# A change to a kernel

A Trainium2 kernel in raw Bass. Each change is traced through the code before it is run; then its result is given, and at the end why.

## The inputs

From the reference program:

~~~python
kernel_name = 'mk_prb_d1_jaxref_r4_b26716'
_drawn_inputs = setup_inputs
def setup_inputs(seed: int=0):
    np.random.seed(seed)
    _w = jnp.asarray
    def _L0_attn_setup():
        import jax, jax.numpy as jnp
        import numpy as np
        import math
        D_MODEL = 512
        NUM_HEADS = 16
        HEAD_DIM = D_MODEL // NUM_HEADS
        key = jax.random.key(seed)
        k_x, k_wqkv, k_bqkv, k_wo, k_bo = jax.random.split(key, 5)
        B, S = (2, 512)
        scale = 1.0 / math.sqrt(D_MODEL)
        return {'x': jax.random.normal(k_x, (B, S, D_MODEL), dtype=jnp.float32), 'w_qkv': jax.random.normal(k_wqkv, (3 * D_MODEL, D_MODEL), dtype=jnp.float32) * scale, 'b_qkv': jax.random.normal(k_bqkv, (3 * D_MODEL,), dtype=jnp.float32) * 0.01, 'w_out': jax.random.normal(k_wo, (D_MODEL, D_MODEL), dtype=jnp.float32) * scale, 'b_out': jax.random.normal(k_bo, (D_MODEL,), dtype=jnp.float32) * 0.01}
    _L0_attn_in = _L0_attn_setup()
    def _L0_ffn_setup():
        import jax, jax.numpy as jnp
        import numpy as np
        HIDDEN = 512
        INTER = 1408
        B, S = (2, 512)
        def _ternary(key, shape):
            return jax.random.randint(key, shape, -1, 2).astype(jnp.float32)
        key = jax.random.key(seed)
        ks = jax.random.split(key, 7)
        x = jax.random.normal(ks[0], (B, S, HIDDEN), dtype=jnp.float32)
        gate_w = _ternary(ks[1], (INTER, HIDDEN))
        up_w = _ternary(ks[2], (INTER, HIDDEN))
        down_w = _ternary(ks[3], (HIDDEN, INTER))
        gate_s = jax.random.uniform(ks[4], (INTER,), minval=0.01, maxval=0.1, dtype=jnp.float32)
        up_s = jax.random.uniform(ks[5], (INTER,), minval=0.01, maxval=0.1, dtype=jnp.float32)
        down_s = jax.random.uniform(ks[6], (HIDDEN,), minval=0.01, maxval=0.1, dtype=jnp.float32)
        return {'x': x, 'gate_w': gate_w, 'up_w': up_w, 'down_w': down_w, 'gate_s': gate_s, 'up_s': up_s, 'down_s': down_s}
    _L0_ffn_in = _L0_ffn_setup()
    _d = {'L0_attn_x': _L0_attn_in['x'], 'L0_attn_w_qkv': _L0_attn_in['w_qkv'], 'L0_attn_b_qkv': _L0_attn_in['b_qkv'], 'L0_attn_w_out': _L0_attn_in['w_out'], 'L0_attn_b_out': _L0_attn_in['b_out'], 'L0_ffn_gate_w': _L0_ffn_in['gate_w'], 'L0_ffn_up_w': _L0_ffn_in['up_w'], 'L0_ffn_down_w': _L0_ffn_in['down_w'], 'L0_ffn_gate_s': _L0_ffn_in['gate_s'], 'L0_ffn_up_s': _L0_ffn_in['up_s'], 'L0_ffn_down_s': _L0_ffn_in['down_s']}
    _x0 = _d['L0_attn_x']
    _d['L0_attn_x'] = jax.random.normal(jax.random.fold_in(jax.random.key(seed), 1), (16, 512, 512), dtype=_x0.dtype)
    del _x0
    return _d
def setup_inputs(seed=0):
    import zlib
    import numpy as np
    out = dict(_drawn_inputs(seed))
    spreads = {}
    factors = {'L0_attn_b_qkv': 8.0, 'L0_attn_b_out': 8.0}
    for name, (base, spread) in spreads.items():
        noise = np.random.default_rng([zlib.crc32(name.encode()), seed]).standard_normal(out[name].shape)
        drawn = base * np.exp(spread * noise) if base else spread * noise
        out[name] = jnp.asarray(drawn.astype(out[name].dtype))
    for name, factor in factors.items():
        out[name] = (out[name] * factor).astype(out[name].dtype)
    return out
~~~

## The kernel

This version passes the check below. Parts that the changes do not touch are left out, as marked.

~~~python
from contextlib import ExitStack
import math
import concourse.bass as bass
from concourse import mybir
F32 = mybir.dt.float32
F16 = mybir.dt.float16
I32 = mybir.dt.int32
ALU = mybir.AluOpType
ACT = mybir.ActivationFunctionType
AX = mybir.AxisListType.X
ABSMAX = bass.bass_isa.ReduceOp.absmax
P = 128
B, S, D = 16, 512, 512
H, HD = 16, 32
FF = 1408
EPS = 1e-5
DC = D // P
TT = S // P
NT = FF // P
QK = 2 * D // P
E3 = 3 * D
HG = P // HD
KQ = 3 * HD
MROWS = 2
KS_ROWS = KQ + MROWS
MSCALE = 1024.0
BIGHALF = 32768.0
OW = 66
HSHIFT = 2.0 ** -7
# ... lines 30 to 36 stand in the diff
    qk_hi=QK, v_hi=TT, max_stored=H, exp_done=H, p_hi=H, o_lo_part=H, tanh_done=NT, h_hi=NT,
    attn_t_done=DC, x_t_done=DC,
    qk_lo=QK, v_biased=TT, v_lo=TT, block_max=4 * H, max_hi=H, max_lo=H, gated=NT, hidden=NT, h_lo=NT,
    o_recip=H, o_sum=H, o_norm=H, o_hi=H, o_lo=H,
# ... lines 41 to 60 stand in the diff
            return ctx.enter_context(nc.sbuf_tensor(name, shape, dt))
        weights = sb("weights", [P, 2 * (DC * (E3 + D + 2 * FF) + NT * D)], F16)
# ... lines 63 to 69 stand in the diff
        ident = sb("ident", [P, P], F16)
        big_ident = sb("big_ident", [P, P], F16)
        future = sb("future", [P, P], F16)
        bqk = sb("bqk", [P, QK])
        gs = sb("gs", [P, NT])
        us = sb("us", [P, NT])
        tanh_scale = sb("tanh_scale", [P, NT])
        h_scale = sb("h_scale", [P, NT])
# ... lines 78 to 81 left out
        cst = sb("cst", [P, 8])
# ... lines 83 to 89 left out
        minus_max = sb("minus_max", [P, TT])
        max_hl = sb("max_hl", [P, TT, 2], F16)
        o_lo_sb = sb("o_lo_sb", [P, TT, HD])
        o_tmp = sb("o_tmp", [P, TT, HD])
        l_recip = sb("l_recip", [P, TT])
        ps = ctx.enter_context(nc.psum_tensor("ps", [P, 8, 512], F32))
        ps_flat = ps[:, :, :].rearrange("p b n -> p (b n)")
# ... lines 97 to 99 left out
        o_ht = o_p + n_p
        o_oh = o_ht + n_h
        def area(offset, n):
            return arena[:, offset:offset + n]
        ks = area(o_ks, n_stack).rearrange("p (s n) -> p s n", s=H)
        qs = area(o_qs, n_stack).rearrange("p (s n) -> p s n", s=H)
        vv = area(o_vv, n_v).rearrange("p (k h w) -> p k h w", k=TT, h=H)
        p32 = [area(o_p + 2 * PW * i, 2 * PW).bitcast(F32) for i in range(2)]
        p32_blocks = [area(o_p + 2 * PW * i, 2 * 3 * 512).bitcast(F32)
                      .rearrange("p (a n) -> p a n", a=3)[:, :, 0:P] for i in range(2)]
# ... lines 110 to 116 stand in the diff
        res = area(o_vv, 2 * TT * D).bitcast(F32).rearrange("p (t n) -> p t n", t=TT)
        x_in = area(o_p, 2 * TT * D).bitcast(F32).rearrange("p (t n) -> p t n", t=TT)
        x_hl = area(o_p + 2 * TT * D, 2 * TT * D).rearrange("p (w t n) -> p w t n", w=2, t=TT)
        sizes = [DC * E3, DC * D, DC * FF, DC * FF, NT * D]
# ... lines 121 to 124 left out
        wqkv, wout, wgate, wup, wdown = [[wview(i, w, c) for w in range(2)]
                                         for i, c in enumerate([DC, DC, DC, DC, NT])]
# ... lines 127 to 130 left out
        sem = {n: ctx.enter_context(nc.semaphore(n)) for n in PER}
        weights_loaded = [ctx.enter_context(nc.semaphore(f"weights_loaded{i}")) for i in range(5)]
        smalls_loaded = ctx.enter_context(nc.semaphore("smalls_loaded"))
        matrix_max = ctx.enter_context(nc.semaphore("matrix_max"))
        max_reduced = ctx.enter_context(nc.semaphore("max_reduced"))
        scales_done = ctx.enter_context(nc.semaphore("scales_done"))
        w_hi_done = ctx.enter_context(nc.semaphore("w_hi_done"))
        w_lo_done = ctx.enter_context(nc.semaphore("w_lo_done"))
# ... lines 139 to 145 stand in the diff
        N_SCALES_ALL = 14
        N_CONSTS = 8
        @block.sync
        def _(sp):
# ... lines 150 to 156 left out
            ]):
                sp.dma_start(dst, src, allow_slow_non_contiguous=True).then_inc(smalls_loaded, 16)
            for i in PREP:
                if i == 4:
                    sp.wait_ge(w_lo_done, 1)
                sp.dma_start(staged[i].rearrange("p (c n) -> p c n", c=chunks[i]),
                             sources[i].rearrange("(c p) n -> p c n", p=P)).then_inc(weights_loaded[i], 16)
# ... lines 164 to 176 stand in the diff
                for t in range(TT):
                    sp.dma_start(res[:, t, :], x[b].rearrange("(t p) n -> p t n", p=P)[:, t, :])\
                      .then_inc(sem["res_loaded"], 16)
                for t in range(TT):
                    sp.wait_ge(sem["out_added"], at(b, "out_added", t + 1))
                    sp.dma_start(out[b].rearrange("(t p) n -> p t n", p=P)[:, t, :], res[:, t, :])\
                      .then_inc(sem["out_stored"], 16)
# ... lines 184 to 187 left out
            sp.wait_ge(sem["out_stored"], B * PER["out_stored"])
        @block.tensor
        def _(pe):
            def mm(o, l, r, start, stop):
                return nc.tensor.matmul(o, lhsT=l, rhs=r, start=start, stop=stop, skip_group_check=True)
# ... lines 193 to 209 left out
            gu_has_lo = pe.value_load(lo_flag[0:1, 0:1].bitcast(I32))
            down_has_lo = pe.value_load(lo_flag[0:1, 1:2].bitcast(I32))
            def three(o, wts, rhs_of, wsl, n):
                for k, (a, v) in enumerate([(0, 0), (1, 0), (0, 1)]):
# ... lines 214 to 250 stand in the diff
                    for n, (qts) in enumerate([(3,), (0, 2), (1,)]):
                        if n == 2 and s > 0:
                            pe.wait_ge(sem["exp_done"], at(b, "exp_done", s))
                        for qt in qts:
                            bank, col = AOFF[qt]
                            w = (qt + 1) * P
                            mm(ps[:, bank, col:col + w], qs[0:KQ, s, qt * P:(qt + 1) * P],
                               ks[0:KQ, s, 0:w], True, False)
                            last = mm(ps[:, bank, col + w - P:col + w], big_ident[:, :], future[:, :], False, True)
                        last.then_inc(sem["max_scores_ready"], 1)
                def max_rows(s):
                    pe.wait_ge(sem["max_lo"], at(b, "max_lo", s + 1))
                    for qt in range(TT):
                        last = mm(ps[0:MROWS, 3, qt * P:(qt + 1) * P], max_hl[:, qt, :], ident[:, :], True, True)
                    last.then_inc(sem["max_rows_ready"], 1)
                def scores(s):
                    pe.wait_ge(sem["max_stored"], at(b, "max_stored", s + 1))
                    for kt in (0, 1, 3, 2):
                        w = S - kt * P
                        last = mm(ps_flat[:, POFF[kt]:POFF[kt] + w], ks[0:KS_ROWS, s, kt * P:(kt + 1) * P],
# ... lines 271 to 277 stand in the diff
                    else:
                        pe.wait_ge(sem["o_sum"], at(b, "o_sum", s))
                    pe.wait_ge(sem["p_lo"], at(b, "p_lo", s + 1))
                    for qt in range(TT):
                        for kt in range(qt + 1):
                            cols = slice(POFF[kt] + (qt - kt) * P, POFF[kt] + (qt - kt + 1) * P)
                            mm(ps[:, 5, qt * OW:(qt + 1) * OW], ph[s % 2][:, cols], vv[:, kt, h, :], kt == 0, False)
# ... lines 285 to 328 stand in the diff
                    pe.wait_ge(sem["hidden"], at(b, "hidden", NT))
                    for c in range(DC):
                        for w in range(2):
                            for t in range(TT):
                                last = nc.tensor.transpose(
# ... lines 334 to 336 left out
                def project(t):
                    pe.wait_ge(sem["ffn_scaled"], at(b, "ffn_scaled", t + 1))
                    if t == 0:
                        pe.wait_ge(sem["attn_t_done"], at(b, "attn_t_done", DC))
                    toks = slice(t * P, (t + 1) * P)
                    for k, (a, v) in enumerate([(0, 0), (1, 0), (0, 1)]):
                        for c in range(DC):
# ... lines 344 to 353 stand in the diff
                if not last_row:
                    turn_x(b + 1)
                project(2)
# ... lines 357 to 362 left out
        def _(act):
            act.wait_ge(scales_done, N_SCALES)
            for n, i in enumerate(PREP):
                if i == 4:
                    act.wait_ge(scales_done, 2 * N_SCALES)
                nc.scalar.activation(weights[:, offs[i]:offs[i] + sizes[i]], staged[i], ACT.Copy,
                                     scale=inv[:, i:i + 1]).then_inc(w_hi_done, 1)
            act.wait_ge(scales_done, N_SCALES_ALL)
            def keep_x(b, first):
                if not first:
                    act.wait_ge(sem["up_ready"], at(b - 1, "up_ready", NT))
                for c in range(DC):
                    act.wait_ge(sem["x_turned"], at(b, "x_turned", c + 1))
                    nc.scalar.copy(x_t[:, c, :, :].rearrange("p w n -> p (w n)"),
# ... lines 377 to 432 stand in the diff
                        act.wait_ge(sem["scores_ready"], at(b, "scores_ready", H))
                    nc.scalar.copy(o_t[:, c, :, :].rearrange("p w n -> p (w n)"),
                                   ps[:, 4 + c, :].bitcast(F16)).then_inc(sem["attn_t_done"], 1)
                if not last_row:
# ... lines 437 to 442 left out
        def _(dve):
# ... lines 444 to 507 left out
                dve.wait_ge(sem["x_loaded"], at(b, "x_loaded", 16))
# ... lines 509 to 515 left out
            def normalise(b, t):
                dve.wait_ge(sem["ln_rstd"], at(b, "ln_rstd", 1))
                v.tensor_scalar(x_in[:, t, :], x_in[:, t, :], moments[:, t, 0:1], rstd[:, t:t + 1],
                                ALU.subtract, ALU.mult).then_inc(sem["ln_norm"], 1)
                dve.wait_ge(sem["ln_norm"], at(b, "ln_norm", t + 1))
                v.tensor_copy(x_hl[:, 0, t, :], x_in[:, t, :]).then_inc(sem["ln_hi"], 1)
                dve.wait_ge(sem["ln_hi"], at(b, "ln_hi", t + 1))
                v.tensor_tensor(x_hl[:, 1, t, :], x_in[:, t, :], x_hl[:, 0, t, :], ALU.subtract)\
                    .then_inc(sem["ln_lo"], 1)
            layernorm(0, True)
# ... lines 526 to 593 stand in the diff
                                           in1=ffn_out[:, t, :], op0=ALU.mult, op1=ALU.add)\
                        .then_inc(sem["both_added"], 1)
                    dve.wait_ge(sem["both_added"], at(b, "both_added", t + 1))
                    dve.wait_ge(sem["x_plus_bias"], at(b, "x_plus_bias", t + 1))
# ... lines 598 to 614 stand in the diff
                    combine(t)
            row(0, False)
            with dve.Fori(1, B - 1) as b:
                row(b, False)
            row(B - 1, True)
        @block.gpsimd
        def _(pool):
# ... lines 622 to 649 left out
                    pool.wait_ge(sem["out_stored"], at(b - 1, "out_stored", 16 * TT))
                edge = vv[:, :, :, HD:HD + 2].rearrange("p k h w -> p (k h) w")
                pool.wait_ge(sem["x_t_done"], at(b, "x_t_done", DC)).then_inc(wait_over["pool"], 1)
# ... lines 653 to 658 left out
                    g.tensor_tensor(pl[s % 2], p32[s % 2], ph[s % 2], ALU.subtract).then_inc(sem["p_lo"], 1)
# ... lines 660 to 663 left out
                        pool.wait_ge(sem["exp_done"], at(b, "exp_done", s + 1)).then_inc(wait_over["pool"], 1)
# ... lines 665 to 673 left out
                    pool.wait_ge(sem["res_loaded"], at(b, "res_loaded", 16 * TT))
# ... lines 675 to 679 left out
            row(B - 1, True)
def kernel(L0_attn_x, L0_attn_w_qkv, L0_attn_b_qkv, L0_attn_w_out, L0_attn_b_out, L0_ffn_gate_w, L0_ffn_up_w,
           L0_ffn_down_w, L0_ffn_gate_s, L0_ffn_up_s, L0_ffn_down_s):
# ... lines 683 to 689 stand in the diff
        "gate_t": np.asarray(L0_ffn_gate_w).T, "up_t": np.asarray(L0_ffn_up_w).T,
        "down_t": np.asarray(L0_ffn_down_w).T,
# ... lines 692 to 699 left out
~~~

## The check

Each version is built for the chip and then run in the instruction-level simulator with its race detector on. The run must end, and the outputs must be finite and agree with the reference within bounds. A version can fail by a data race, a semaphore race, a deadlock, NaN or inf, wrong values, a read of memory that it has not written, or a refusal by the build. The simulator fills memory that was never written with NaN and refuses most reads of bytes that still belong to an earlier tile.

## Change 1, to the kernel above

~~~diff
--- before.py
+++ after.py
@@ -30,7 +30,30 @@
 PW = 1280
 POFF = [0, 512, 1024, 896]
 AOFF = [(4, 0), (2, 256), (4, 128), (3, 0)]
-N_STACK_DMA = 12
+PARTS = dict(v=3, q=3, k=3, g=2, u=2)
+QK_BEFORE = {1: 1, 3: 2, 5: 3}
+ITEMS = [("v", 2), ("v", 3)]
+for f in range(NT):
+    if f in QK_BEFORE:
+        ITEMS += [("q", QK_BEFORE[f]), ("k", QK_BEFORE[f])]
+    ITEMS += [("g", f), ("u", f)]
+STEPS = range(-1, H + 1)
+PLACES = {-1: (3, 3, 2)} | {s: (2, 1, 1) for s in range(H - 1)}
+def lay_out():
+    parts = [(n, k) for n, (kind, _) in enumerate(ITEMS) for k in range(PARTS[kind])]
+    placed, ends = {}, {}
+    for step, counts in PLACES.items():
+        for place, count in enumerate(counts):
+            placed[step, place], parts = parts[:count], parts[count:]
+            for n, k in placed[step, place]:
+                if k == PARTS[ITEMS[n][0]] - 1:
+                    ends.setdefault((step, place), []).append(n)
+    assert not parts
+    return placed, ends
+PLACED, ENDS = lay_out()
+def qk_count(kind, t):
+    return 2 * t + (kind == "k") + 1
+STACK_DMAS = 6
 PER = dict(
     qk_ready=QK, v_ready=TT, max_scores_ready=3 * H, max_rows_ready=H, scores_ready=H, pv_ready=H,
     gate_ready=NT, up_ready=NT, down_ready=TT, proj_ready=TT, attn_turned=DC, x_turned=DC,
@@ -41,20 +64,14 @@
     ffn_scaled=TT, both_added=TT, out_added=TT,
     ln_stats=TT, ln_moments=TT, ln_vareps=1, ln_norm=TT, ln_hi=TT, ln_lo=TT, ln_rstd=1,
     masked=H, p_lo=H, ones_set=1, x_plus_bias=TT,
-    q_stacked=16 * N_STACK_DMA, k_stacked=16 * N_STACK_DMA, x_loaded=16, res_loaded=16 * TT,
+    stacked0=16 * STACK_DMAS * DC, stacked1=16 * STACK_DMAS * DC, stacked2=16 * STACK_DMAS * DC,
+    stacked3=16 * STACK_DMAS * DC, x_loaded=16, res_loaded=16 * TT,
     out_stored=16 * TT,
 )
 LN_SEMS = {"ln_stats", "ln_moments", "ln_vareps", "ln_norm", "ln_hi", "ln_lo", "ln_rstd", "x_loaded",
            "x_turned", "x_t_done"}
 def at(b, name, n):
     return b * PER[name] + n
-def gate_step(f):
-    return -1 + (f * H) // NT
-STEPS = range(-1, H + 1)
-GATE_AT = {gate_step(f): f for f in range(NT)}
-UP_AT = {gate_step(f) + 1: f for f in range(NT)}
-def head_of(slot):
-    return (slot % DC) * HG + slot // DC
 def block_program(nc, x, w_qkv_t, b_qkv, w_out_t, b_out, gate_t, up_t, down_t, gate_s, up_s, down_s, out):
     with ExitStack() as ctx:
         def sb(name, shape, dt=F32):
@@ -63,7 +80,8 @@
         x_t = sb("x_t", [P, DC, 2, S], F16)
         n_stack, n_v, n_p, n_h, n_o = H * S, TT * H * OW, 8 * PW, 2 * NT * S, 2 * TT * D
         arena = sb("arena", [P, 2 * n_stack + n_v + n_p + n_h + n_o], F16)
-        hidden_tmp = sb("hidden_tmp", [P, S])
+        stage = sb("stage", [P, 2, 2, 2, S], F16)
+        hidden_tmp = sb("hidden_tmp", [P, 2, S])
         bout_bc = sb("bout_bc", [P, D])
         downs_bc = sb("downs_bc", [P, D])
         bv_bc = sb("bv_bc", [P, D])
@@ -110,7 +128,6 @@
         ph = [area(o_p + 4 * PW + PW * i, PW) for i in range(2)]
         pl = [area(o_p + 6 * PW + PW * i, PW) for i in range(2)]
         h_t = area(o_ht, n_h).rearrange("p (w i n) -> p w i n", w=2, i=NT)
-        stage = area(o_ht, 4 * DC * S).rearrange("p (s w t n) -> p s w t n", s=2, w=2, t=DC)
         o_hl = area(o_oh, n_o).rearrange("p (w t n) -> p w t n", w=2, t=TT)
         o_t = area(o_qs, 2 * DC * S).rearrange("p (c w n) -> p c w n", c=DC, w=2)
         ffn_out = area(o_qs + 2 * DC * S, 2 * TT * D).bitcast(F32).rearrange("p (t n) -> p t n", t=TT)
@@ -139,7 +156,7 @@
         lo_found = ctx.enter_context(nc.semaphore("lo_found"))
         flags_done = ctx.enter_context(nc.semaphore("flags_done"))
         consts_done = ctx.enter_context(nc.semaphore("consts_done"))
-        wait_over = {e: ctx.enter_context(nc.semaphore(f"wait_over_{e}")) for e in ("dve", "pool")}
+        wait_over = {e: ctx.enter_context(nc.semaphore(f"wait_over_{e}")) for e in ("dve", "pool", "sp")}
         block = ctx.enter_context(nc.Block())
         PREP = [0, 2, 3, 1, 4]
         N_SCALES = 3
@@ -164,13 +181,20 @@
             sp.wait_ge(w_lo_done, 5)
             sp.dma_start(x_in, x[0].rearrange("(t p) n -> p t n", p=P)).then_inc(sem["x_loaded"], 16)
             def row(b, last):
-                for side, (dst, name) in enumerate([(qs, "q_stacked"), (ks, "k_stacked")]):
-                    sp.wait_ge(sem["qk_lo"], at(b, "qk_lo", DC * (side + 1)))
+                for t in range(DC):
                     for j in range(HG):
-                        for g in range(3):
-                            part = [(0, 0, 1), (0, 1, 0)][side][g]
-                            sp.dma_start(dst[g * HD:(g + 1) * HD, j * DC:(j + 1) * DC, :],
-                                         stage[j * HD:(j + 1) * HD, side, part, :, :]).then_inc(sem[name], 16)
+                        name = f"stacked{j}"
+                        if t:
+                            sp.wait_ge(sem[name], at(b, name, 16 * STACK_DMAS * t)).then_inc(wait_over["sp"], 1)
+                        for side, dst in enumerate([qs, ks]):
+                            if j == 0:
+                                sp.wait_ge(sem["qk_lo"], at(b, "qk_lo", 2 * t + side + 1))\
+                                  .then_inc(wait_over["sp"], 1)
+                            for g in range(3):
+                                part = [(0, 0, 1), (0, 1, 0)][side][g]
+                                sp.dma_start(dst[g * HD:(g + 1) * HD, t * HG + j, :],
+                                             stage[j * HD:(j + 1) * HD, t % 2, side, part, :])\
+                                  .then_inc(sem[name], 16)
                 sp.wait_ge(sem["pv_ready"], at(b, "pv_ready", H))
                 if not last:
                     sp.dma_start(x_in, x[b + 1].rearrange("(t p) n -> p t n", p=P)).then_inc(sem["x_loaded"], 16)
@@ -214,37 +238,74 @@
                     for c in range(n):
                         last = mm(o, wts[a][:, c, wsl], rhs_of(v, c), k == 0 and c == 0, k == 2 and c == n - 1)
                 return last
-            def ffn_in(o, wts, i):
-                cols = slice(i * P, (i + 1) * P)
-                for c in range(DC):
-                    mm(o, wts[0][:, c, cols], x_t[:, c, 0, :], c == 0, False)
-                with pe.If(gu_has_lo != 0):
+            def row(b, first, last_row):
+                def qk_part(bank, kind, t, k):
+                    a, v = [(0, 0), (1, 0), (0, 1)][k]
+                    col = (t + (DC if kind == "k" else 0)) * P
                     for c in range(DC):
-                        mm(o, wts[1][:, c, cols], x_t[:, c, 0, :], False, False)
-                for c in range(DC):
-                    last = mm(o, wts[0][:, c, cols], x_t[:, c, 1, :], False, c == DC - 1)
-                return last
-            def row(b, first, last_row):
-                for n in range(QK):
-                    if n == 0:
-                        pe.wait_ge(sem["x_t_done"], at(b, "x_t_done", DC))
-                    if n < 4 and not first:
+                        last = mm(ps[:, bank, :], wqkv[a][:, c, col:col + P], x_t[:, c, v, :],
+                                  k == 0 and c == 0, k == 2 and c == DC - 1)
+                    if k == 2:
+                        last.then_inc(sem["qk_ready"], 1)
+                def v_part(bank, t, k):
+                    a, v = [(0, 0), (1, 0), (0, 1)][k]
+                    for c in range(DC):
+                        last = mm(ps[:, bank, :], x_t[:, c, v, t * P:(t + 1) * P], wqkv[a][:, c, 2 * D:E3],
+                                  k == 0 and c == 0, k == 2 and c == DC - 1)
+                    if k == 2:
+                        last.then_inc(sem["v_ready"], 1)
+                def ffn_part(bank, wts, f, k, name):
+                    cols = slice(f * P, (f + 1) * P)
+                    for c in range(DC):
+                        last = mm(ps[:, bank, :], wts[0][:, c, cols], x_t[:, c, k, :], k == 0 and c == 0,
+                                  k == 1 and c == DC - 1)
+                    if k == 1:
+                        last.then_inc(sem[name], 1)
+                    else:
+                        with pe.If(gu_has_lo != 0):
+                            for c in range(DC):
+                                mm(ps[:, bank, :], wts[1][:, c, cols], x_t[:, c, 0, :], False, False)
+                def bank_read(n):
+                    if n < 2:
+                        return
+                    kind, i = ITEMS[n - 2]
+                    if kind == "v":
+                        pe.wait_ge(sem["v_biased"], at(b, "v_biased", i + 1))
+                    elif kind == "g":
+                        pe.wait_ge(sem["gated"], at(b, "gated", i + 1))
+                    elif kind == "u":
+                        pe.wait_ge(sem["hidden"], at(b, "hidden", i + 1))
+                    else:
+                        pe.wait_ge(sem["qk_lo"], at(b, "qk_lo", qk_count(kind, i)))
+                def fill(step, place):
+                    for n, k in PLACED.get((step, place), []):
+                        kind, i = ITEMS[n]
+                        bank = 6 + n % 2
+                        if k == 0:
+                            bank_read(n)
+                        if kind == "v":
+                            v_part(bank, i, k)
+                        elif kind in "qk":
+                            qk_part(bank, kind, i, k)
+                        elif kind == "g":
+                            ffn_part(bank, wgate, i, k, "gate_ready")
+                        else:
+                            ffn_part(bank, wup, i, k, "up_ready")
+                pe.wait_ge(sem["x_t_done"], at(b, "x_t_done", DC))
+                for n, kind in enumerate("qk"):
+                    if not first:
                         pe.wait_ge(sem["both_added"], at(b - 1, "both_added", n + 1))
-                    if n >= 4:
-                        pe.wait_ge(sem["qk_lo"], at(b, "qk_lo", n - 3))
-                    three(ps[:, n % 4, :], wqkv, lambda v, c: x_t[:, c, v, :], slice(n * P, (n + 1) * P), DC)\
-                        .then_inc(sem["qk_ready"], 1)
-                for t in range(TT):
-                    for k, (a, v) in enumerate([(0, 0), (1, 0), (0, 1)]):
-                        for c in range(DC):
-                            last = mm(ps[:, 4 + t, :], x_t[:, c, v, t * P:(t + 1) * P],
-                                      wqkv[a][:, c, 2 * D:E3], k == 0 and c == 0, k == 2 and c == DC - 1)
-                    last.then_inc(sem["v_ready"], 1)
+                    for k in range(3):
+                        qk_part(n, kind, 0, k)
+                for t in range(2):
+                    for k in range(3):
+                        v_part(4 + t, t, k)
                 def scores_for_max(s):
+                    name = f"stacked{s % HG}"
+                    pe.wait_ge(sem[name], at(b, name, 16 * STACK_DMAS * (s // HG + 1)))
                     if s == 0:
-                        pe.wait_ge(sem["q_stacked"], at(b, "q_stacked", 16 * N_STACK_DMA))
-                        pe.wait_ge(sem["k_stacked"], at(b, "k_stacked", 16 * N_STACK_DMA))
-                        pe.wait_ge(sem["qk_lo"], at(b, "qk_lo", QK))
+                        if not first:
+                            pe.wait_ge(sem["both_added"], at(b - 1, "both_added", 4))
                         pe.wait_ge(sem["v_biased"], at(b, "v_biased", 1))
                     else:
                         pe.wait_ge(sem["max_stored"], at(b, "max_stored", s))
@@ -271,7 +332,7 @@
                                   qs[0:KS_ROWS, s, kt * P:S], True, True)
                     last.then_inc(sem["scores_ready"], 1)
                 def values(s):
-                    h = head_of(s)
+                    h = s
                     if s == 0:
                         pe.wait_ge(sem["v_lo"], at(b, "v_lo", TT))
                         pe.wait_ge(sem["ones_set"], at(b, "ones_set", 1))
@@ -285,44 +346,33 @@
                             last = mm(ps[:, 5, qt * OW:qt * OW + HD + 2], pl[s % 2][:, cols],
                                       vv[:, kt, h, 0:HD + 2], False, kt == qt)
                     last.then_inc(sem["pv_ready"], 1)
-                for step in STEPS:
+                for step in STEPS[:-2]:
                     nxt, val = step + 1, step - 1
-                    if nxt < H:
-                        scores_for_max(nxt)
-                    if step in UP_AT:
-                        f = UP_AT[step]
-                        if f == 0:
-                            pe.wait_ge(sem["v_biased"], at(b, "v_biased", TT))
-                        else:
-                            pe.wait_ge(sem["hidden"], at(b, "hidden", f))
-                        ffn_in(ps[:, 7, :], wup, f).then_inc(sem["up_ready"], 1)
-                    if nxt < H:
-                        max_rows(nxt)
+                    scores_for_max(nxt)
+                    fill(step, 0)
+                    max_rows(nxt)
+                    fill(step, 1)
+                    scores(nxt)
                     if 0 <= val:
                         values(val)
-                    if nxt < H:
-                        scores(nxt)
-                    if step in GATE_AT:
-                        f = GATE_AT[step]
-                        if f == 0:
-                            pe.wait_ge(sem["v_biased"], at(b, "v_biased", TT))
-                        else:
-                            pe.wait_ge(sem["gated"], at(b, "gated", f))
-                        ffn_in(ps[:, 6, :], wgate, f).then_inc(sem["gate_ready"], 1)
+                    fill(step, 2)
                 def down(t):
                     if t == 0:
-                        pe.wait_ge(sem["h_hi"], at(b, "h_hi", NT))
-                        pe.wait_ge(sem["h_lo"], at(b, "h_lo", NT))
+                        pe.wait_ge(sem["h_lo"], at(b, "h_lo", NT - 1))
                         pe.wait_ge(sem["exp_done"], at(b, "exp_done", H))
                         pe.wait_ge(sem["max_stored"], at(b, "max_stored", H))
                     toks = slice(t * P, (t + 1) * P)
-                    for i in range(NT):
-                        mm(ps[:, t, :], h_t[:, 0, i, toks], wdown[0][:, i, :], i == 0, False)
-                    with pe.If(down_has_lo != 0):
-                        for i in range(NT):
-                            mm(ps[:, t, :], h_t[:, 0, i, toks], wdown[1][:, i, :], False, False)
-                    for i in range(NT):
-                        last = mm(ps[:, t, :], h_t[:, 1, i, toks], wdown[0][:, i, :], False, i == NT - 1)
+                    groups = [range(NT - 1), range(NT - 1, NT)] if t == 0 else [range(NT)]
+                    for tiles in groups:
+                        if NT - 1 in tiles:
+                            pe.wait_ge(sem["h_lo"], at(b, "h_lo", NT))
+                        for i in tiles:
+                            mm(ps[:, t, :], h_t[:, 0, i, toks], wdown[0][:, i, :], i == 0, False)
+                        with pe.If(down_has_lo != 0):
+                            for i in tiles:
+                                mm(ps[:, t, :], h_t[:, 0, i, toks], wdown[1][:, i, :], False, False)
+                        for i in tiles:
+                            last = mm(ps[:, t, :], h_t[:, 1, i, toks], wdown[0][:, i, :], False, i == NT - 1)
                     last.then_inc(sem["down_ready"], 1)
                 def turn_attention():
                     pe.wait_ge(sem["o_lo"], at(b, "o_lo", H))
@@ -344,10 +394,12 @@
                             last = mm(ps[:, t, :], o_t[:, c, v, toks], wout[a][:, c, :],
                                       k == 0 and c == 0, k == 2 and c == DC - 1)
                     last.then_inc(sem["proj_ready"], 1)
+                values(H - 2)
                 down(0)
+                values(H - 1)
                 down(1)
+                down(2)
                 turn_attention()
-                down(2)
                 down(3)
                 project(0)
                 project(1)
@@ -377,56 +429,75 @@
                                    ps[:, 4 + c, :].bitcast(F16)).then_inc(sem["x_t_done"], 1)
             keep_x(0, True)
             def row(b, last_row):
-                for n in range(QK):
-                    act.wait_ge(sem["qk_ready"], at(b, "qk_ready", n + 1))
-                    nc.scalar.activation(stage[:, n // DC, 0, n % DC, :], ps[:, n % 4, :], ACT.Identity,
-                                         bias=bqk[:, n:n + 1]).then_inc(sem["qk_hi"], 1)
-                if not (isinstance(b, int) and b == 0):
-                    act.wait_ge(sem["out_stored"], at(b - 1, "out_stored", 16 * TT))
-                for t in range(TT):
+                def qk_hi(bank, kind, t):
+                    n = qk_count(kind, t)
+                    act.wait_ge(sem["qk_ready"], at(b, "qk_ready", n))
+                    tile = t + (DC if kind == "k" else 0)
+                    nc.scalar.activation(stage[:, t % 2, int(kind == "k"), 0, :], ps[:, bank, :], ACT.Identity,
+                                         bias=bqk[:, tile:tile + 1]).then_inc(sem["qk_hi"], 1)
+                def v_hi(t):
                     act.wait_ge(sem["v_biased"], at(b, "v_biased", t + 1))
-                    nc.scalar.copy(vv[:, t, :, 0:HD], hidden_tmp[:, :].rearrange("p (h d) -> p h d", h=H))\
+                    if t == 0 and not (isinstance(b, int) and b == 0):
+                        act.wait_ge(sem["out_stored"], at(b - 1, "out_stored", 16 * TT))
+                    nc.scalar.copy(vv[:, t, :, 0:HD], hidden_tmp[:, t % 2, :].rearrange("p (h d) -> p h d", h=H))\
                         .then_inc(sem["v_hi"], 1)
+                def tanh(bank, f):
+                    act.wait_ge(sem["gate_ready"], at(b, "gate_ready", f + 1))
+                    if f < 2:
+                        act.wait_ge(sem["v_lo"], at(b, "v_lo", TT))
+                    else:
+                        act.wait_ge(sem["h_lo"], at(b, "h_lo", f - 1))
+                    nc.scalar.activation(hidden_tmp[:, f % 2, :], ps[:, bank, :], ACT.Tanh,
+                                         scale=tanh_scale[:, f:f + 1]).then_inc(sem["tanh_done"], 1)
+                def h_hi(f):
+                    act.wait_ge(sem["hidden"], at(b, "hidden", f + 1))
+                    nc.scalar.copy(h_t[:, 0, f, :], hidden_tmp[:, f % 2, :]).then_inc(sem["h_hi"], 1)
+                def first_read(step, place):
+                    for n in ENDS.get((step, place), []):
+                        kind, i = ITEMS[n]
+                        if kind in "qk":
+                            qk_hi(6 + n % 2, kind, i)
+                        elif kind == "g":
+                            tanh(6 + n % 2, i)
+                def second_read(step, place):
+                    for n in ENDS.get((step, place), []):
+                        kind, i = ITEMS[n]
+                        if kind == "v":
+                            v_hi(i)
+                        elif kind == "u":
+                            h_hi(i)
+                qk_hi(0, "q", 0)
+                qk_hi(1, "k", 0)
+                v_hi(0)
+                v_hi(1)
                 for step in STEPS:
                     nxt, val = step + 1, step - 1
+                    first_read(step - 1, 2)
                     if 0 <= step < H:
                         act.wait_ge(sem["masked"], at(b, "masked", step + 1))
                         if step >= 2:
                             act.wait_ge(sem["pv_ready"], at(b, "pv_ready", step - 1))
                         nc.scalar.copy(ph[step % 2], p32[step % 2]).then_inc(sem["p_hi"], 1)
-                    if step - 1 in GATE_AT:
-                        f = GATE_AT[step - 1]
-                        act.wait_ge(sem["gate_ready"], at(b, "gate_ready", f + 1))
-                        if f == 0:
-                            act.wait_ge(sem["v_lo"], at(b, "v_lo", TT))
-                        else:
-                            act.wait_ge(sem["h_lo"], at(b, "h_lo", f))
-                        nc.scalar.activation(hidden_tmp[:, :], ps[:, 6, :], ACT.Tanh,
-                                             scale=tanh_scale[:, f:f + 1]).then_inc(sem["tanh_done"], 1)
+                    first_read(step, 0)
+                    second_read(step - 1, 2)
                     if nxt < H:
                         act.wait_ge(sem["max_rows_ready"], at(b, "max_rows_ready", nxt + 1))
                         nc.scalar.copy(qs[KQ:KS_ROWS, nxt, :], ps[0:MROWS, 3, :]).then_inc(sem["max_stored"], 1)
+                    second_read(step, 0)
+                    first_read(step, 1)
+                    if nxt < H:
+                        act.wait_ge(sem["scores_ready"], at(b, "scores_ready", nxt + 1))
+                        if nxt >= 2:
+                            act.wait_ge(sem["p_lo"], at(b, "p_lo", nxt - 1))
+                        nc.scalar.activation(p32[nxt % 2], ps_flat[:, 0:PW], ACT.Exp,
+                                             scale=cst[:, 0:1]).then_inc(sem["exp_done"], 1)
                     if 0 <= val:
                         act.wait_ge(sem["pv_ready"], at(b, "pv_ready", val + 1))
                         if val:
                             act.wait_ge(sem["o_sum"], at(b, "o_sum", val))
                         nc.scalar.copy(o_lo_sb[:, :, :], ps[:, 5, 0:TT * OW].rearrange(
                             "p (t w) -> p t w", t=TT)[:, :, HD + 2:OW]).then_inc(sem["o_lo_part"], 1)
-                    if nxt < H:
-                        act.wait_ge(sem["scores_ready"], at(b, "scores_ready", nxt + 1))
-                        if nxt >= 2:
-                            act.wait_ge(sem["p_lo"], at(b, "p_lo", nxt - 1))
-                        elif not (isinstance(b, int) and b == 0) or nxt == 0:
-                            act.wait_ge(sem["x_t_done"], at(b, "x_t_done", DC))
-                        nc.scalar.activation(p32[nxt % 2], ps_flat[:, 0:PW], ACT.Exp,
-                                             scale=cst[:, 0:1]).then_inc(sem["exp_done"], 1)
-                    if step in UP_AT:
-                        f = UP_AT[step]
-                        act.wait_ge(sem["hidden"], at(b, "hidden", f + 1))
-                        if f == 0:
-                            act.wait_ge(sem["k_stacked"], at(b, "k_stacked", 16 * N_STACK_DMA))
-                            act.wait_ge(sem["q_stacked"], at(b, "q_stacked", 16 * N_STACK_DMA))
-                        nc.scalar.copy(h_t[:, 0, f, :], hidden_tmp[:, :]).then_inc(sem["h_hi"], 1)
+                    second_read(step, 1)
                 for c in range(DC):
                     act.wait_ge(sem["attn_turned"], at(b, "attn_turned", c + 1))
                     if c == 0:
@@ -526,68 +597,110 @@
             for t in range(TT):
                 normalise(0, t)
             def row(b, last_row):
-                for n in range(QK):
-                    dve.wait_ge(sem["qk_hi"], at(b, "qk_hi", n + 1))
-                    v.scalar_tensor_tensor(out=stage[:, n // DC, 1, n % DC, :], in0=ps[:, n % 4, :],
-                                           scalar=bqk[:, n:n + 1], in1=stage[:, n // DC, 0, n % DC, :],
+                def qk_lo(bank, kind, t):
+                    n = qk_count(kind, t)
+                    dve.wait_ge(sem["qk_hi"], at(b, "qk_hi", n))
+                    tile = t + (DC if kind == "k" else 0)
+                    v.scalar_tensor_tensor(out=stage[:, t % 2, int(kind == "k"), 1, :], in0=ps[:, bank, :],
+                                           scalar=bqk[:, tile:tile + 1],
+                                           in1=stage[:, t % 2, int(kind == "k"), 0, :],
                                            op0=ALU.add, op1=ALU.subtract).then_inc(sem["qk_lo"], 1)
-                for t in range(TT):
+                def v_bias(bank, t):
                     dve.wait_ge(sem["v_ready"], at(b, "v_ready", t + 1))
-                    if t:
-                        dve.wait_ge(sem["v_lo"], at(b, "v_lo", t))
-                    v.tensor_tensor(hidden_tmp[:, :], ps[:, 4 + t, :], bv_bc[:, :], ALU.add)\
+                    if t >= 2:
+                        dve.wait_ge(sem["v_lo"], at(b, "v_lo", t - 1))
+                    v.tensor_tensor(hidden_tmp[:, t % 2, :], ps[:, bank, :], bv_bc[:, :], ALU.add)\
                         .then_inc(sem["v_biased"], 1)
+                def v_lo(t):
                     dve.wait_ge(sem["v_hi"], at(b, "v_hi", t + 1))
-                    v.tensor_tensor(vv[:, t, :, HD + 2:OW], hidden_tmp[:, :].rearrange("p (h d) -> p h d", h=H),
+                    v.tensor_tensor(vv[:, t, :, HD + 2:OW],
+                                    hidden_tmp[:, t % 2, :].rearrange("p (h d) -> p h d", h=H),
                                     vv[:, t, :, 0:HD], ALU.subtract).then_inc(sem["v_lo"], 1)
-                for step in STEPS:
+                def gated(bank, f):
+                    dve.wait_ge(sem["tanh_done"], at(b, "tanh_done", f + 1))
+                    v.scalar_tensor_tensor(out=hidden_tmp[:, f % 2, :], in0=hidden_tmp[:, f % 2, :], scalar=1.0,
+                                           in1=ps[:, bank, :], op0=ALU.add, op1=ALU.mult).then_inc(sem["gated"], 1)
+                def hidden(bank, f):
+                    dve.wait_ge(sem["gated"], at(b, "gated", f + 1))
+                    dve.wait_ge(sem["up_ready"], at(b, "up_ready", f + 1))
+                    v.scalar_tensor_tensor(out=hidden_tmp[:, f % 2, :], in0=hidden_tmp[:, f % 2, :],
+                                           scalar=h_scale[:, f:f + 1], in1=ps[:, bank, :], op0=ALU.mult,
+                                           op1=ALU.mult).then_inc(sem["hidden"], 1)
+                def h_lo(f):
+                    dve.wait_ge(sem["h_hi"], at(b, "h_hi", f + 1))
+                    v.tensor_tensor(h_t[:, 1, f, :], hidden_tmp[:, f % 2, :], h_t[:, 0, f, :], ALU.subtract)\
+                        .then_inc(sem["h_lo"], 1)
+                def first_read(step, place):
+                    for n in ENDS.get((step, place), []):
+                        kind, i = ITEMS[n]
+                        bank = 6 + n % 2
+                        if kind == "v":
+                            v_bias(bank, i)
+                        elif kind in "qk":
+                            qk_lo(bank, kind, i)
+                        elif kind == "g":
+                            gated(bank, i)
+                        else:
+                            hidden(bank, i)
+                def second_read(step, place):
+                    for n in ENDS.get((step, place), []):
+                        kind, i = ITEMS[n]
+                        if kind == "v":
+                            v_lo(i)
+                        elif kind == "u":
+                            h_lo(i)
+                def row_max(s):
+                    for n, qts in enumerate([(3,), (0, 2), (1,)]):
+                        dve.wait_ge(sem["max_scores_ready"], at(b, "max_scores_ready", 3 * s + n + 1))
+                        for qt in qts:
+                            bank, col = AOFF[qt]
+                            v.tensor_reduce(minus_max[:, qt:qt + 1], ps[:, bank, col:col + (qt + 1) * P], AX,
+                                            ALU.max, negate=True).then_inc(sem["block_max"], 1)
+                    dve.wait_ge(sem["block_max"], at(b, "block_max", 4 * s + 4))
+                    v.tensor_scalar(max_hl[:, :, 0], minus_max[:, :], 1.0 / MSCALE, None, ALU.mult)\
+                        .then_inc(sem["max_hi"], 1)
+                    dve.wait_ge(sem["max_hi"], at(b, "max_hi", s + 1))
+                    v.scalar_tensor_tensor(out=max_hl[:, :, 1], in0=minus_max[:, :], scalar=1.0 / MSCALE,
+                                           in1=max_hl[:, :, 0], op0=ALU.mult, op1=ALU.subtract)\
+                        .then_inc(sem["max_lo"], 1)
+                def attention_out(h):
+                    o_ps = ps[:, 5, 0:TT * OW].rearrange("p (t w) -> p t w", t=TT)
+                    cols = slice(h * HD, (h + 1) * HD)
+                    dve.wait_ge(sem["o_lo_part"], at(b, "o_lo_part", h + 1))
+                    v.reciprocal(l_recip[:, :], o_ps[:, :, HD]).then_inc(sem["o_recip"], 1)
+                    v.tensor_tensor(o_tmp[:, :, :], o_ps[:, :, 0:HD], o_lo_sb[:, :, :], ALU.add)\
+                        .then_inc(sem["o_sum"], 1)
+                    dve.wait_ge(sem["o_sum"], at(b, "o_sum", h + 1))
+                    v.tensor_tensor(o_tmp[:, :, :], o_tmp[:, :, :],
+                                    l_recip[:, :].unsqueeze(2).to_broadcast([P, TT, HD]), ALU.mult)\
+                        .then_inc(sem["o_norm"], 1)
+                    dve.wait_ge(sem["o_norm"], at(b, "o_norm", h + 1))
+                    v.tensor_copy(o_hl[:, 0, :, cols], o_tmp[:, :, :]).then_inc(sem["o_hi"], 1)
+                    dve.wait_ge(sem["o_hi"], at(b, "o_hi", h + 1))
+                    v.tensor_tensor(o_hl[:, 1, :, cols], o_tmp[:, :, :], o_hl[:, 0, :, cols], ALU.subtract)\
+                        .then_inc(sem["o_lo"], 1)
+                    dve.wait_ge(sem["o_lo"], at(b, "o_lo", h + 1))
+                qk_lo(0, "q", 0)
+                qk_lo(1, "k", 0)
+                for t in range(2):
+                    v_bias(4 + t, t)
+                for t in range(2):
+                    v_lo(t)
+                for step in STEPS[:-2]:
                     nxt, val = step + 1, step - 1
-                    if nxt < H:
-                        for n, qts in enumerate([(3,), (0, 2), (1,)]):
-                            dve.wait_ge(sem["max_scores_ready"], at(b, "max_scores_ready", 3 * nxt + n + 1))
-                            for qt in qts:
-                                bank, col = AOFF[qt]
-                                v.tensor_reduce(minus_max[:, qt:qt + 1], ps[:, bank, col:col + (qt + 1) * P], AX,
-                                                ALU.max, negate=True).then_inc(sem["block_max"], 1)
-                        dve.wait_ge(sem["block_max"], at(b, "block_max", 4 * nxt + 4))
-                        v.tensor_scalar(max_hl[:, :, 0], minus_max[:, :], 1.0 / MSCALE, None, ALU.mult)\
-                            .then_inc(sem["max_hi"], 1)
-                        dve.wait_ge(sem["max_hi"], at(b, "max_hi", nxt + 1))
-                        v.scalar_tensor_tensor(out=max_hl[:, :, 1], in0=minus_max[:, :], scalar=1.0 / MSCALE,
-                                               in1=max_hl[:, :, 0], op0=ALU.mult, op1=ALU.subtract)\
-                            .then_inc(sem["max_lo"], 1)
-                    if step in UP_AT:
-                        f = UP_AT[step]
-                        dve.wait_ge(sem["tanh_done"], at(b, "tanh_done", f + 1))
-                        v.scalar_tensor_tensor(out=hidden_tmp[:, :], in0=hidden_tmp[:, :], scalar=1.0,
-                                               in1=ps[:, 6, :], op0=ALU.add, op1=ALU.mult).then_inc(sem["gated"], 1)
-                        dve.wait_ge(sem["gated"], at(b, "gated", f + 1))
-                        dve.wait_ge(sem["up_ready"], at(b, "up_ready", f + 1))
-                        v.scalar_tensor_tensor(out=hidden_tmp[:, :], in0=hidden_tmp[:, :],
-                                               scalar=h_scale[:, f:f + 1], in1=ps[:, 7, :], op0=ALU.mult,
-                                               op1=ALU.mult).then_inc(sem["hidden"], 1)
+                    first_read(step - 1, 2)
+                    second_read(step - 1, 1)
+                    row_max(nxt)
+                    first_read(step, 0)
+                    second_read(step - 1, 2)
+                    first_read(step, 1)
+                    second_read(step, 0)
                     if 0 <= val:
-                        h = head_of(val)
-                        o_ps = ps[:, 5, 0:TT * OW].rearrange("p (t w) -> p t w", t=TT)
-                        cols = slice(h * HD, (h + 1) * HD)
-                        dve.wait_ge(sem["o_lo_part"], at(b, "o_lo_part", val + 1))
-                        v.reciprocal(l_recip[:, :], o_ps[:, :, HD]).then_inc(sem["o_recip"], 1)
-                        v.tensor_tensor(o_tmp[:, :, :], o_ps[:, :, 0:HD], o_lo_sb[:, :, :], ALU.add)\
-                            .then_inc(sem["o_sum"], 1)
-                        dve.wait_ge(sem["o_sum"], at(b, "o_sum", val + 1))
-                        v.tensor_tensor(o_tmp[:, :, :], o_tmp[:, :, :],
-                                        l_recip[:, :].unsqueeze(2).to_broadcast([P, TT, HD]), ALU.mult)\
-                            .then_inc(sem["o_norm"], 1)
-                        dve.wait_ge(sem["o_norm"], at(b, "o_norm", val + 1))
-                        v.tensor_copy(o_hl[:, 0, :, cols], o_tmp[:, :, :]).then_inc(sem["o_hi"], 1)
-                        dve.wait_ge(sem["o_hi"], at(b, "o_hi", val + 1))
-                        v.tensor_tensor(o_hl[:, 1, :, cols], o_tmp[:, :, :], o_hl[:, 0, :, cols], ALU.subtract)\
-                            .then_inc(sem["o_lo"], 1)
-                        dve.wait_ge(sem["o_lo"], at(b, "o_lo", val + 1))
-                    if step in UP_AT:
-                        dve.wait_ge(sem["h_hi"], at(b, "h_hi", f + 1))
-                        v.tensor_tensor(h_t[:, 1, f, :], hidden_tmp[:, :], h_t[:, 0, f, :], ALU.subtract)\
-                            .then_inc(sem["h_lo"], 1)
+                        attention_out(val)
+                first_read(H - 2, 2)
+                second_read(H - 2, 1)
+                second_read(H - 2, 2)
+                attention_out(H - 2)
                 def combine(t):
                     dve.wait_ge(sem["proj_ready"], at(b, "proj_ready", t + 1))
                     v.scalar_tensor_tensor(out=ffn_out[:, t, :], in0=ps[:, t, :], scalar=cst[:, 1:2],
@@ -598,17 +711,19 @@
                     v.tensor_tensor(res[:, t, :], res[:, t, :], ffn_out[:, t, :], ALU.add)\
                         .then_inc(sem["out_added"], 1)
                 for t in range(TT):
+                    if t == 3 and not last_row:
+                        for i in range(TT):
+                            normalise(b + 1, i)
                     dve.wait_ge(sem["down_ready"], at(b, "down_ready", t + 1))
                     if t == 0:
                         dve.wait_ge(sem["scores_ready"], at(b, "scores_ready", H))
                     v.scalar_tensor_tensor(out=ffn_out[:, t, :], in0=ps[:, t, :], scalar=cst[:, 2:3],
                                            in1=downs_bc[:, :], op0=ALU.mult, op1=ALU.mult)\
                         .then_inc(sem["ffn_scaled"], 1)
-                    if t == 1 and not last_row:
+                    if t == 0:
+                        attention_out(H - 1)
+                    if t == 2 and not last_row:
                         layernorm(b + 1, False)
-                if not last_row:
-                    for t in range(TT):
-                        normalise(b + 1, t)
                 for t in range(TT):
                     if t == 0:
                         dve.wait_ge(sem["ffn_scaled"], at(b, "ffn_scaled", TT))
@@ -683,7 +798,7 @@
     import numpy as np
     import concourse.bacc as bacc
     from concourse.bass_utils import run_bass_kernel_spmd
-    nc = bacc.Bacc("TRN2", target_bir_lowering=False, num_devices=1)
+    nc = bacc.Bacc("TRN2", target_bir_lowering=False, num_devices=1, dynamic_dma_scratch_size=2048)
     arrays = {
         "x": L0_attn_x, "w_qkv_t": np.asarray(L0_attn_w_qkv).T, "b_qkv": L0_attn_b_qkv,
         "w_out_t": np.asarray(L0_attn_w_out).T, "b_out": L0_attn_b_out,
~~~

### Trace

1. The diff, in order.
- Constants: `ITEMS`, `PLACES`, `PLACED` and `ENDS` replace the gate and up steps. `STACK_DMAS = 6` is new.
- Semaphores: `q_stacked` and `k_stacked` become `stacked0..3`, and `wait_over["sp"]` is added.
- Buffers: `stage` becomes its own `[P,2,2,2,S]` F16 tensor, and `hidden_tmp` gains a second slot.
- SP: stacking DMAs run per tile t and group j.
- PE: the later q, k and v tiles, gate and up go through `fill(step, place)` on banks 6 and 7. `values(H-2)`, `down(0)`, `values(H-1)` interleave, and `down(2)` moves before `turn_attention`.
- ACT and DVE: reads move into `first_read` and `second_read`. ACT's x_t_done wait before Exp goes, and DVE normalises before t == 3.
- Builder: `dynamic_dma_scratch_size=2048`.

2. Do the part counts match? v gives 2·3 = 6, q and k give 6·3 = 18, and g and u give 22·2 = 44, so 68 in all. `PLACES` gives 8 + 15·4 = 68, so `assert not parts` holds.
First places: (-1,0) holds the three parts of v2, (-1,1) those of v3, (-1,2) those of g0. (0,0) ends u0. q1 ends at (1,0) and k1 at (1,2).
Middle and last: q2 ends at (4,1), k2 at (5,0), q3 at (8,0), k3 at (8,2), g10 at (14,0) and u10 at (14,2). `STEPS[:-2]` is -1..14, so nxt reaches 15.

3. Does SBUF fit? Bytes per partition: weights 2·(19456+5632)·2 = 100352; x_t 8192; arena 46208·2 = 92416; stage 8192; hidden_tmp 4096; three broadcasts 6144. That is 219392. The identities and `future` add 768, and the printed small tensors about 1.3 KiB, giving about 221500. The Trainium skill gives 224 KiB active, 229376; less 2048 of scratch that is 227328. Roughly 5.8 KB remains for the few allocations left out. The printed total fits.

4. Can `stage` be overwritten under a DMA? q2 reuses slot 0. Its qk_ready comes from PE in step 4, after `scores_for_max(0..3)` waited for all 96 counts of each `stacked0..3`. q3 in step 8 follows the waits for s = 4..7, made in steps 3..6. The next row's t=0 follows the waits for s = 8..11. The matmul increment carries this order to ACT. The slot reuse closes.

5. Can counts of two DMA batches mix on `stacked{j}`? Within a row, SP waits `at(b, name, 16 * STACK_DMAS * t)` before the next batch on that name. PE's thresholds are full batches: 96, 192, 288, 384. They close at those multiples.

6. Does dropping x_t_done before Exp expose `x_in` or `x_hl`, which share bytes with p32? PE waits x_t_done at the row's start, and Exp waits `scores_ready`, which a later matmul raises. The transposes that read `x_hl` are before it. That closes.

7. Banks at row start: q0 and k0 use banks 0 and 1 behind both_added 1 and 2. v0 and v1 use banks 4 and 5 behind x_t_done. `scores_for_max(0)` waits both_added 4 for banks 2 and 3, and v_biased 1 for bank 4. Those closings hold for every row after the first too.

8. Run row 0 on each engine, in issue order. DVE first:
- qk_lo(q0), qk_lo(k0), v_bias(0), v_bias(1), v_lo(0), v_lo(1). `v_lo` stands at 2.
- Step -1: `first_read(-2,2)` and `second_read(-2,1)` are empty, then row_max(0), then `first_read(-1,0)` = v_bias(2), then `first_read(-1,1)` = v_bias(3), then `second_read(-1,0)` = v_lo(2). `v_lo` stands at 3.
- Step 0: `first_read(step - 1, 2)` is `first_read(-1,2)`, and `ENDS[-1,2]` is [2], the item g0. So gated(0) comes next, with `dve.wait_ge(sem["tanh_done"], at(b, "tanh_done", f + 1))`, that is 1. Only after it comes `second_read(step - 1, 1)` = v_lo(3).

9. ACT on the same stretch: qk_hi twice, v_hi(0), v_hi(1). Step -1 does the max row copy of head 0, `second_read(-1,0)` = v_hi(2), Exp of head 0, then `second_read(-1,1)` = v_hi(3). Step 0 opens with `first_read(-1,2)` = tanh(6, 0). It waits gate_ready 1, which PE supplies from `fill(-1,2)` once `bank_read(2)` sees v_biased 3. Then comes `if f < 2: act.wait_ge(sem["v_lo"], at(b, "v_lo", TT))`, that is v_lo ≥ 4.

10. Is there another source for the fourth count of `v_lo`? The only increment is in DVE's `v_lo(t)`, called for t = 0, 1 before the steps, for t = 2 by ENDS[-1,0] and for t = 3 by ENDS[-1,1]. The last call sits in step 0's `second_read(step - 1, 1)`, behind gated(0). In row 0 `at` adds nothing, so no earlier row's count can help.
The circle: ACT's tanh(0) waits v_lo = 4; DVE's v_lo(3) stands behind gated(0) in DVE's stream; gated(0) waits tanh_done = 1; tanh(0) raises it. The Trainium skill's overview gives each engine its own instruction stream with its own program counter, and the PSUM page calls the VectorE and ScalarE queues strict FIFO. v_lo(3) therefore cannot pass the blocked wait.

11. Could gated(0) land in a different place? The counts of -1 are (3, 3, 2), and g has two parts, so k = 1 of g0 is the eighth part, in (-1,2). The hold is independent of timing. PE then stops in step 0 at `max_rows(1)`, because max_lo 2 needs DVE's row_max(1), also behind gated(0).

12. The later gate waits: tanh(f) for f ≥ 2 needs h_lo count f-1, i.e. h_lo(f-2). For f=2, gated(2) follows row_max in step 3, while h_lo(0) is `second_read(0,0)` at the end of step 0. That is not circular; only the `f < 2` branch against v3's place is.

13. The tail: DVE's attention_out(14) precedes its wait for down_ready 1, and PE issues values(14) before down(0). values(15) needs o_sum 15, from attention_out(14). attention_out(15) follows the first scaling, and turn_attention waits for it. No second cycle appears there. The GpSimd lines around `ln_rstd` are left out.

14. Weighing: the slot, bank and count checks before the stop close on the printed lines, the space sum has room, and no earlier unwritten read or bad value shows. The cycle of step 10 is reached in the first row on every schedule: v_lo is stuck at 3 and tanh_done at 0. The forecast is a deadlock.

Verdict before the run: it deadlocks (chance of passing: 3 in 100).

### Result

The version deadlocked.

~~~text
DeadlockException: Deadlock detected!
simulate(): machine quiescent with 54 timeline(s) still parked — deadlock:
  core 0 I-5171: parked on SemWait { wait: SyncWait { sync_type: semaphore, id: 124, ant_name: Some("v_lo"), wait_mode: sem_ge_imm, wait_value: Some(4), wait_reg: None }, receive_overhead_ns: 8 }
  core 0 I-6202: parked on SemWait { wait: SyncWait { sync_type: semaphore, id: 118, ant_name: Some("tanh_done"), wait_mode: sem_ge_imm, wait_value: Some(1), wait_reg: None }, receive_overhead_ns: 7 }
[cut]
~~~

## Trying a fix

Step 10 of the trace found it: `v_lo` wait_value 4 (I-5171) is ACT's tanh(0), and `tanh_done` 1 (I-6202) is DVE's gated(0). The message is cut after these. The repair tried here issues v_lo(3) before gated(0), keeping the `hidden_tmp` guard.

~~~diff
--- before.py
+++ after.py
@@ -689,6 +689,6 @@
                 for step in STEPS[:-2]:
                     nxt, val = step + 1, step - 1
+                    second_read(step - 1, 1)
                     first_read(step - 1, 2)
-                    second_read(step - 1, 1)
                     row_max(nxt)
                     first_read(step, 0)
~~~

v_lo(3) needs only v_hi(3), which ACT issues at the end of step -1, so `v_lo` reaches 4 before gated(0) blocks. `ENDS` has only v3 and q2 at place 1, and q2 has no second read, so no other order moves and no count changes. Bank reads and later tanh waits follow without a circle. The risk is a race or stall that this early deadlock hid, in the tail or the left-out lines. Chance of passing: 82 in 100.

The patched version passed the check.

The pass confirms that issuing `v_lo(3)` ahead of `gated(0)` ends the deadlock, and that no fault hidden by it trips the check; the patched version was not run on a chip. The patch is a cure that keeps the change's schedule. `tanh(6, 0)` still waits for all four `v_lo`, though slot 0 of `hidden_tmp` needs three, so the overlap of tanh(0) with `v_lo(3)` stays given up. The `f < 2` wait is another place to mend.

## Why change 1 failed

The deciding rule comes from the Trainium skill's big-picture page: every engine has its own instruction stream, so an instruction cannot overtake a wait issued ahead of it in that stream.

In the earlier passing kernel a `v_lo` wait for `TT` also stood before the first tanh, but DVE issued all four `v_lo` operations in a loop before `for step in STEPS`.

A chip would hang too, since the cycle depends on no timing; not run.

The trace in hindsight. The forecast of a deadlock was right, and steps 8 to 10 decided it. Step 11 shows that the place of g0 is fixed by the counts (3, 3, 2).

Recounted: 68 parts against 8 + 60, arena 46208 elements, the printed large buffers 219392 bytes, stacking thresholds 96, 192, 288, 384.

Step 3's margin rests on allocations left out. The patched version passes with two DVE lines exchanged, which settles the doubts on space, `stage` reuse and the tail as far as the check goes. Step 12's finding that no later gate wait is circular agrees with that pass.

To carry over. When a software pipeline moves work into shared steps, write out each engine's issue order for the first steps and check that no wait asks for a count whose increment stands behind an instruction waiting on the waiter. When an SBUF buffer gains slots, a wait need only cover the last use of the slot that is overwritten; a wait that covers all slots, as in the patched version, is still correct as long as it closes no cycle.
